# A change to a kernel

A Trainium2 kernel in raw Bass. Each change is traced through the code before it is run; then its result is given, and at the end why.

## The inputs

From the reference program:

~~~python
kernel_name = 'mk_adaln_d1_jaxref_r8_40161d'
_drawn_inputs = setup_inputs
def setup_inputs(seed: int=0):
    np.random.seed(seed)
    _w = jnp.asarray
    def _L0_attn_setup():
        import jax, jax.numpy as jnp
        import numpy as np
        B, L, E, H = (4, 128, 128, 16)
        D = E // H
        SPARSITY = 0.4
        NEG_INF = jnp.float32(-1e+30)
        key = jax.random.key(seed)
        ks = jax.random.split(key, 8)
        s = 0.02
        return {'hidden_states': jax.random.normal(ks[0], (B, L, E), jnp.float32), 'qkv_w': jax.random.normal(ks[1], (3 * E, E), jnp.float32) * s, 'qkv_b': jax.random.normal(ks[2], (3 * E,), jnp.float32) * s, 'r_w1': jax.random.normal(ks[3], (E // 4, E), jnp.float32) * s, 'r_b1': jax.random.normal(ks[4], (E // 4,), jnp.float32) * s, 'r_w2': jax.random.normal(ks[5], (H, E // 4), jnp.float32) * s, 'r_b2': jax.random.normal(ks[6], (H,), jnp.float32) * s}
    _L0_attn_in = _L0_attn_setup()
    def _L0_ffn_setup():
        import jax, jax.numpy as jnp
        import numpy as np
        B, T, D, E = (4, 128, 128, 8)
        HD = 4 * D
        key = jax.random.key(seed)
        k1, k2, k3, k4 = jax.random.split(key, 4)
        std = 0.5 * D ** (-0.5)
        bound = 3.0 ** 0.5 * std
        x = jax.random.normal(k1, (B, T, D), dtype=jnp.float32)
        router_w = jax.random.normal(k2, (E, D), dtype=jnp.float32) * 0.02
        expert_fc = jax.random.uniform(k3, (E, D, HD), dtype=jnp.float32, minval=-bound, maxval=bound)
        expert_proj = jax.random.normal(k4, (E, D, HD), dtype=jnp.float32) * 0.02
        return {'x': x, 'router_w': router_w, 'expert_fc': expert_fc, 'expert_proj': expert_proj}
    _L0_ffn_in = _L0_ffn_setup()
    _L0_c = _w((lambda *s: np.random.randn(*s).astype(np.float32) * 0.05)(1, 128))
    _L0_wmod = _w((lambda *s: np.random.randn(*s).astype(np.float32) * 0.05)(128, 6 * 128) * 128 ** (-0.5))
    _d = {'L0_attn_hidden_states': _L0_attn_in['hidden_states'], 'L0_attn_qkv_w': _L0_attn_in['qkv_w'], 'L0_attn_qkv_b': _L0_attn_in['qkv_b'], 'L0_attn_r_w1': _L0_attn_in['r_w1'], 'L0_attn_r_b1': _L0_attn_in['r_b1'], 'L0_attn_r_w2': _L0_attn_in['r_w2'], 'L0_attn_r_b2': _L0_attn_in['r_b2'], 'L0_ffn_router_w': _L0_ffn_in['router_w'], 'L0_ffn_expert_fc': _L0_ffn_in['expert_fc'], 'L0_ffn_expert_proj': _L0_ffn_in['expert_proj'], 'L0_c': _L0_c, 'L0_wmod': _L0_wmod}
    _x0 = _d['L0_attn_hidden_states']
    _d['L0_attn_hidden_states'] = jax.random.normal(jax.random.fold_in(jax.random.key(seed), 1), (1, 2048, 128), dtype=_x0.dtype)
    del _x0
    return _d
def setup_inputs(seed=0):
    import zlib
    import numpy as np
    out = dict(_drawn_inputs(seed))
    spreads = {}
    factors = {'L0_attn_qkv_w': 8.0,
     'L0_attn_qkv_b': 8.0,
     'L0_attn_r_w1': 8.0,
     'L0_attn_r_b1': 8.0,
     'L0_attn_r_w2': 8.0}
    for name, (base, spread) in spreads.items():
        noise = np.random.default_rng([zlib.crc32(name.encode()), seed]).standard_normal(out[name].shape)
        drawn = base * np.exp(spread * noise) if base else spread * noise
        out[name] = jnp.asarray(drawn.astype(out[name].dtype))
    for name, factor in factors.items():
        out[name] = (out[name] * factor).astype(out[name].dtype)
    return out
~~~

## The kernel

This version passes the check below. Parts that the changes do not touch are left out, as marked.

~~~python
import itertools
from contextlib import ExitStack
import concourse.bass as bass
from concourse import mybir
P = 128
F32 = mybir.dt.float32
BF16 = mybir.dt.bfloat16
FP16 = mybir.dt.float16
I32 = mybir.dt.int32
U32 = mybir.dt.uint32
ALU = mybir.AluOpType
ACT = mybir.ActivationFunctionType
AX = mybir.AxisListType
L = 2048
E = 128
# ... lines 16 to 18 left out
NT = L // P
NP = H // 2
# ... lines 21 to 24 left out
BLOCKS = 7
SHARED = 3
STEPS = 13
# ... lines 28 to 31 left out
PARTS = 3
# ... lines 33 to 40 left out
for after, kind in ((60, "turn_k"), (54, "turn_m_even"), (22, "turn_m_odd"), (9, "index"), (5, "turn_o")):
    UNITS.insert(after + 1, kind)
RING = 3
NE = 8
HD = 4 * E
SLOT_TILES = NT + NE
assert len(UNITS) % RING == 0
ROUNDS = 11
CHUNKS = 8
CT = L // CHUNKS
def constants():
# ... lines 52 to 61 left out
    add = np.zeros((P, NP, STEPS))
# ... lines 63 to 88 left out
def build(nc, x, w_q, w_kv, b_q, b_kv, w_r1, b_r1, w_r2, b_r2, c_col, wmod, w_route, w_fc, w_proj, const, out):
# ... lines 90 to 93 left out
    slots_dram = nc.dram_tensor("slots_dram", (SLOT_TILES * P, E), F32, kind="Internal").ap()
    y_dram = nc.dram_tensor("y_dram", (SLOT_TILES * P, E), F32, kind="Internal").ap()
    with ExitStack() as ctx:
        def sb(name, shape, dt=F32):
            return ctx.enter_context(nc.sbuf_tensor(name, shape, dt))
        def ps(name, shape, dt=F32):
            return ctx.enter_context(nc.psum_tensor(name, shape, dt))
        def sem(name):
            return ctx.enter_context(nc.semaphore(name))
        X = sb("X", [P, NT, E])
        C = sb("C", [P, NCONST])
        WQ = sb("WQ", [P, E])
        WKV = sb("WKV", [P, 2 * E])
        WR1 = sb("WR1", [P, RH])
# ... lines 108 to 114 stand in the diff
        csig = sb("csig", [P, 1])
        silu = sb("silu", [P, 1])
# ... lines 117 to 122 stand in the diff
        mv = sb("mv", [P, NT, 2])
        std = sb("std", [P, NT])
        rstd = sb("rstd", [P, NT])
        XN = sb("XN", [P, NT, E])
        HT = sb("HT", [P, SLOT_TILES * P])
        H1 = sb("H1", [P, 512])
        R0 = sb("R0", [P, CT])
        R = sb("R", [P, CT])
        QBUF = sb("QBUF", [P, 3 * L + PARTS * L // 2])
        QF = QBUF[:, 0:L]
        QR = QBUF[:, L:3 * L].rearrange("p (a l) -> p a l", a=2)
        QP = QBUF[:, 3 * L:].bitcast(BF16).rearrange("p (a l) -> p a l", a=PARTS)
        WE = QBUF[:, 0:NE * 2 * HD].rearrange("p (n c) -> p n c", n=NE)
        KV = sb("KV", [P, NT, 2 * E])
# ... lines 137 to 144 left out
        tot = sb("tot", [P, 2])
        offs = sb("offs", [P, 4])
# ... lines 147 to 149 left out
        place16 = sb("place16", [P, P], FP16)
# ... lines 151 to 160 left out
        KS = sb("KS", [P, 2, STEPS, 64], BF16)
        RS = sb("RS", [P, 2, P], BF16)
        VS = sb("VS", [P, 2, STEPS, 32])
        KTM = sb("KTM", [P, 2, STEPS * P], BF16)
        KTE = sb("KTE", [P, 2, STEPS * P], BF16)
        QSM = sb("QSM", [P, 2, L], BF16)
        QSE = sb("QSE", [P, 2, L], BF16)
        identb = sb("identb", [P, P], BF16)
# ... lines 169 to 172 left out
        PR = sb("PR", [P, 2, L])
        work = PR[:, :, :].rearrange("p a (n c) -> p (a n) c", c=CT)
        jnk3 = work[:, 0:3, :]
        SG, SE, W1, W2, W3, W4, W5 = [work[:, 3 + n, :] for n in range(7)]
        posI, rI, aI = [work[:, 10 + n, :].bitcast(I32) for n in range(3)]
        OS = sb("OS", [P, 512])
        REC = sb("REC", [P, 4, 4, 2])
        AT = sb("AT", [P, NT, E])
        gate = sb("gate", [P, 2, E])
        gsign = sb("gsign", [P, 2, E])
        gabs = sb("gabs", [P, 2, E])
        gneg = sb("gneg", [P, 2, E])
        one_cb = sb("one_cb", [P, 1])
        WROUTE = sb("WROUTE", [P, NE])
        lowerb = sb("lowerb", [P, P], BF16)
        onesb = sb("onesb", [P, P], BF16)
        zeros = sb("zeros", [P, E])
# ... lines 190 to 194 left out
        CUM = sb("CUM", [P, 1 + NE * NT])
# ... lines 196 to 205 left out
        X2 = X[:, :, :]
        GAT, XN2 = [ABUF[:, L * n:L * (n + 1)].rearrange("p (t e) -> p t e", e=E) for n in range(2)]
        WB = QSM[:, :, :].bitcast(F32)
        RELU = QSE[:, :, :].bitcast(F32)
        RL, R2 = RELU[:, 0, :].rearrange("p (a c) -> p a c", a=2), RELU[:, 1, :].rearrange("p (a c) -> p a c", a=2)
        WFC, WPROJ = WB[:, :, 0:HD], WB[:, :, HD:]
        YG = XN[:, :, :]
        HS = KV[:, :, :].rearrange("p t c -> p (t c)")[:, 0:SLOT_TILES * P].rearrange("p (t e) -> p t e", e=E)
        H2T = AT[:, :, :].rearrange("p t e -> p (t e)")
        YS = PR[:, :, :].rearrange("p a c -> p (a c)")[:, 0:SLOT_TILES * P].rearrange("p (t e) -> p t e", e=E)
# ... lines 216 to 222 stand in the diff
            return SC[:, pos % RING, :].bitcast(BF16)
        def cc(name):
            a, b = at[name]
            return C[:, a:b]
        ident, same_head, before = cc("ident"), cc("same_head"), cc("before")
        token, blocks, row_add, steps = cc("token"), cc("blocks"), cc("row_add"), cc("steps")
        dve_step = sem("dve_step")
# ... lines 230 to 236 stand in the diff
        silu_ready = sem("silu_ready")
        mod_done = sem("mod_done")
        mod_ready = sem("mod_ready")
# ... lines 240 to 243 left out
        ht_ready = sem("ht_ready")
# ... lines 245 to 251 left out
        kv_ready = sem("kv_ready")
        qpart_a = sem("qpart_a")
        qpart_p = sem("qpart_p")
# ... lines 255 to 259 left out
        pos_done = sem("pos_done")
# ... lines 261 to 276 left out
        init_pool = sem("init_pool")
        init_dve = sem("init_dve")
# ... lines 279 to 307 left out
        slots_zero = sem("slots_zero")
        gate_ready = sem("gate_ready")
# ... lines 310 to 341 left out
        x_t = x[0].rearrange("(t p) e -> p t e", p=P)
        out_t = out[0].rearrange("(t p) e -> p t e", p=P)
        kv_t = kv_dram.rearrange("(t p h) d -> p t (h d)", p=P, h=H)
        LEAD_UNITS = list(range(36)) + ["turn_m_even"] + list(range(36, LEAD))
# ... lines 346 to 365 stand in the diff
                    for row, n in ((0, 3), (3, 2), (5, 1)):
                        sp.dma_start(dst[64 * e + D * row:64 * e + D * (row + n), par, :],
                                     src[0:D * n, :]).then_inc(loaded, 16)
            def m_rows(i, par, e):
                sp.wait_ge([mt_even, mt_odd][e], i + 1)
                dst = QSE[64 * e + KROWS:64 * e + SROWS, par, :].rearrange("a (t q) -> a t q", q=P)
                sp.dma_start(dst, MT[:, e, :]).then_inc([mrow_even, mrow_odd][e], 16)
            def feed(i, b):
                if has(i, 1):
                    if has(i, -1):
                        sp.wait_ge(st_filled, 2 * STEPS * i)
                    load_q(QSE, i + 1, 1 - b, [qse_even, qse_odd][1 - b])
                m_rows(i, b, 1)
                if has(i, 2):
                    sp.wait_ge(s_filled, SUNITS * (i + 1))
# ... lines 381 to 396 left out
            sp.wait_ge(scattered, 16 * NT)
            slots_t = slots_dram.rearrange("(t p) e -> p t e", p=P)
            y_t = y_dram.rearrange("(t p) e -> p t e", p=P)
            sp.dma_start(HS[:, :, :], slots_t).then_inc(slots_in, 16)
            for q in range(SLOT_TILES // 4):
                sp.wait_ge(y_ready, 4 * q + 4)
                sp.dma_start(y_t[:, 4 * q:4 * q + 4, :], YS[:, 4 * q:4 * q + 4, :]).then_inc(y_out, 16)
            for g in range(4):
                sp.wait_ge(out_ready, g + 1)
                sp.dma_start(out_t[:, 4 * g:4 * g + 4, :], GAT[:, 4 * g:4 * g + 4, :]).then_inc(out_in, 16)
            sp.wait_ge(out_in, 64)
            sp.wait_ge(slots_zero, 16)
        @block.gpsimd
# ... lines 410 to 421 stand in the diff
                nc.gpsimd.memset(KS[:, b, :, KROWS:SROWS], 1.0).then_inc(pool_step, 1)
                pool.wait_ge(pool_step, next_step())
                nc.gpsimd.tensor_copy(KS[:, b, 6, KROWS:SROWS], holds.to_broadcast([P, PARTS])).then_inc(pool_step, 1)
# ... lines 425 to 428 left out
                pool.wait_ge(pool_step, next_step())
                nc.gpsimd.tensor_copy(VS[0:64, b, 6, D:D + 1], holds[0:64, :]).then_inc(pool_step, 1)
# ... lines 431 to 442 stand in the diff
                pool.sem_inc(paced, 1)
                nc.gpsimd.tensor_copy(rP[:, :], rF[:, :, bass.ds(2 * i, 1)].rearrange("p t a -> p (t a)"))\
# ... lines 445 to 447 left out
                for t in range(NT):
                    last = nc.gpsimd.tensor_scalar(A1[:, b, 0, t, :], place16[:, :], rP[:, t:t + 1], None, ALU.is_equal)
                last.then_inc(onehot_ready, 1)
# ... lines 451 to 524 left out
            pool.wait_ge(gate_ready, 1)
            pool.wait_ge(o_norm, 2 * NP)
            for g in range(4):
                nc.gpsimd.tensor_tensor(GAT[:, 4 * g:4 * g + 4, :], AT[:, 4 * g:4 * g + 4, :],
                                        gate[:, 0:1, :].to_broadcast([P, 4, E]), ALU.mult).then_inc(gated, 1)
            pool.wait_ge(slot_ready, 1)
            pool.wait_ge(slots_zero, 16)
            for t in range(NT):
                pool.indirect_dma_start(
                    slots_dram, bass.IndirectOffsetOnAxis(ap=slot[:, t:t + 1].bitcast(U32), axis=0), XN2[:, t, :], None,
                    bounds_check=SLOT_TILES * P - 1, oob_is_err=False).then_inc(scattered, 16)
            pool.wait_ge(y_out, 4 * SLOT_TILES)
            for t in range(NT):
                pool.indirect_dma_start(
                    YG[:, t, :], None, y_dram, bass.IndirectOffsetOnAxis(ap=slot[:, t:t + 1].bitcast(U32), axis=0),
# ... lines 540 to 547 stand in the diff
            act.dma_start(WQ[:, :], w_q).then_inc(w_in, 16)
            act.dma_start(WKV[:, :], w_kv).then_inc(w_in, 16)
# ... lines 550 to 576 stand in the diff
            nc.scalar.activation(R0[:, :], SC[:, 1, 0:CT], ACT.Sigmoid, bias=BR2[:, 0:1]).then_inc(score0, 1)
            act.wait_ge(score0, 1)
            nc.scalar.activation(junk[:, :], R0[:, :], ACT.Sigmoid).then_inc(score0, 1)
            for g in range(4):
                act.wait_ge(q_done, g + 1)
                src = ST[:, g // 2, 512 * (g % 2):512 * (g % 2) + 512]
                nc.scalar.activation(QF[:, 512 * g:512 * g + 512], src, ACT.Identity, bias=BQ[:, 0:1])\
# ... lines 584 to 595 stand in the diff
                act.wait_ge(ktr_done, i + 1)
                nc.scalar.activation(KTM[64:128, b, 6 * P:13 * P], bank16(pos)[64:128, 0:7 * P], ACT.Copy)\
                    .then_inc(kt_odd, 1)
            def copy_o(i):
                act.wait_ge(pv_done, STEPS * (i + 1))
                if has(i, -1):
# ... lines 602 to 609 stand in the diff
                act.wait_ge(idx_mm, i - 1)
                nc.scalar.activation(rA[:, :], rF[:, :, bass.ds(2 * i + 1, 1)].rearrange("p t a -> p (t a)"), ACT.Copy)\
                    .then_inc(rA_ready, 1)
                nc.scalar.activation(BP[:, b, :, :], B1[:, bass.ds(2 * i, 2), :, :].rearrange("p e t c -> p e (t c)"),
                                     ACT.Copy).then_inc(bp_ready, 1)
                act.wait_ge(rA_ready, i - 1)
            def distances(i, b, t):
                nc.scalar.activation(apart[:, t, :], place16[:, :], ACT.Abs, scale=-1.0,
                                     bias=rA[:, t:t + 1]).then_inc(apart_ready, 1)
            def onehot_of_distances(i, b):
                act.wait_ge(apart_ready, NT * (i - 1))
                act.wait_ge(idx_mm, i - 1)
                nc.scalar.activation(A1[:, b, 1, :, :], apart[:, :, :], ACT.Relu, scale=-1.0, bias=ones[:, 0:1])\
                    .then_inc(onehot_odd, 1)
            act.wait_ge(onehot_ready, 4)
            take_columns(2, 0)
# ... lines 626 to 631 stand in the diff
                    for half in range(2):
                        act.wait_ge(st_filled, halves_before + 2 * s + half + 1)
                        if has(i, -1) or s >= 2:
                            act.wait_ge(pv_done, steps_before + s - 1)
                        nc.scalar.activation(PR[:, (b + s) % 2, 1024 * half:1024 * half + 1024], ST[:, half, :], ACT.Exp,
# ... lines 637 to 669 left out
            nc.scalar.activation(LE[:, 1, :], LE[:, 0, :], ACT.Exp).then_inc(exp2_done, 1)
# ... lines 671 to 676 left out
            def relu(n, b):
# ... lines 678 to 680 left out
                nc.scalar.activation(RL[:, b, :], SC[:, b, :], ACT.Relu).then_inc(relu_done, 1)
            def y_out_of_psum(n, b):
                act.wait_ge(down_done, n + 1)
                nc.scalar.activation(YS[:, bass.ds(n, 1), :].rearrange("p a e -> p (a e)"), ST[:, b, 0:E], ACT.Copy)\
# ... lines 685 to 688 left out
            with act.Fori(2, SLOT_TILES - 1, 2) as n:
# ... lines 690 to 692 left out
                y_out_of_psum(n, 0)
            y_out_of_psum(SLOT_TILES - 1, 1)
# ... lines 695 to 757 stand in the diff
            v.tensor_scalar(cand[:, 0, :], steps[:, 0:4], 0.5, None, ALU.add).then_inc(dve_step, 1)
            dve.wait_ge(dve_step, next_step())
            for r in range(ROUNDS):
                for k in range(3):
                    v.tensor_scalar(jnk3[:, k, :], R[:, :], cand[:, r, k + 1:k + 2], None, ALU.is_ge, ALU.add,
                                    accum_out=cnt[:, r, k:k + 1]).then_inc(search_dve, 1)
                if r + 1 <= ROUNDS:
                    v.tensor_scalar(etab[:, r, :], steps[:, 4 * (r + 1):4 * (r + 2)], cand[:, r, 0:1], None,
                                    ALU.add).then_inc(dve_step, 1)
# ... lines 767 to 771 left out
                v.scalar_tensor_tensor(cand[:, r + 1, :], nge[:, r:r + 1].to_broadcast([P, 4]),
                                       2.0 ** -4 * 4.0 ** -r, etab[:, r, :], ALU.mult, ALU.add).then_inc(dve_step, 1)
                dve.wait_ge(dve_step, next_step())
            T = cand[:, ROUNDS, 0:1]
            v.tensor_scalar(GT[:, :], R[:, :], T, None, ALU.is_gt, ALU.add, accum_out=tot[:, 0:1])\
                .then_inc(sel_pe, 1)
            v.tensor_scalar(EQ[:, :], R[:, :], T, None, ALU.is_equal, ALU.add, accum_out=tot[:, 1:2])\
                .then_inc(sel_pe, 1)
            dve.wait_ge(sel_pe, 2)
            v.tensor_tensor_scan(SG[:, :], ones[:, 0:1].to_broadcast([P, CT]), GT[:, :], 0.0, ALU.mult, ALU.add)\
                .then_inc(dve_step, 1)
            dve.wait_ge(dve_step, next_step())
            v.tensor_tensor_scan(SE[:, :], ones[:, 0:1].to_broadcast([P, CT]), EQ[:, :], 0.0, ALU.mult, ALU.add)\
# ... lines 785 to 791 stand in the diff
            v.tensor_tensor(need[:, 1:2], need[:, 0:1], offs[:, 1:2], ALU.subtract).then_inc(dve_step, 1)
            dve.wait_ge(dve_step, next_step())
            v.scalar_tensor_tensor(W1[:, :], SE[:, :], need[:, 1:2], EQ[:, :], ALU.is_le, ALU.mult)\
                .then_inc(dve_step, 1)
            dve.wait_ge(dve_step, next_step())
            v.tensor_tensor(W2[:, :], GT[:, :], W1[:, :], ALU.add).then_inc(dve_step, 1)
            dve.wait_ge(dve_step, next_step())
            v.tensor_scalar(W3[:, :], SE[:, :], offs[:, 1:2], need[:, 0:1], ALU.add, ALU.min).then_inc(dve_step, 1)
            dve.wait_ge(dve_step, next_step())
            v.scalar_tensor_tensor(W4[:, :], SG[:, :], offs[:, 0:1], W3[:, :], ALU.add, ALU.add).then_inc(dve_step, 1)
            dve.wait_ge(dve_step, next_step())
            v.tensor_scalar(W5[:, :], W4[:, :], cc("gap_from"), float(GAP), ALU.is_gt, ALU.mult).then_inc(dve_step, 1)
            dve.wait_ge(dve_step, next_step())
            v.tensor_tensor(W3[:, :], W4[:, :], W5[:, :], ALU.add).then_inc(dve_step, 1)
            dve.wait_ge(dve_step, next_step())
            v.scalar_tensor_tensor(W1[:, :], W3[:, :], -1.0 - NOT_KEPT, W2[:, :], ALU.add, ALU.mult)\
                .then_inc(dve_step, 1)
# ... lines 809 to 815 stand in the diff
            v.tensor_single_scalar(aI[:, :], posI[:, :], 7, ALU.logical_shift_right).then_inc(dve_step, 1)
# ... lines 817 to 819 left out
            def index(i, b, pos):
# ... lines 821 to 823 left out
                v.scalar_tensor_tensor(idx[:, b, :], bank(pos)[:, 0:STEPS], float(H),
                                       row_add[:, bass.ds(STEPS * i, STEPS)],
                                       ALU.mult, ALU.add).then_inc(idx_ready, 1)
# ... lines 827 to 832 left out
            def split_max(i, b, e):
                k = 5 * (2 * i + e)
                dve.wait_ge(s_reduced, SUNITS * i + 32 * (e + 1))
                v.tensor_reduce(NM[:, 0, 0:NT], MXU[:, b, 32 * e:32 * e + 32].rearrange("p (n two) -> p n two", two=2),
                                AX.X, ALU.max, negate=True).then_inc(m_chain, 1)
# ... lines 838 to 852 left out
            def copy_kt(i, b, pos):
                dve.wait_ge(ktr_done, i + 1)
                v.tensor_copy(KTM[0:64, b, 0:7 * P], bank16(pos)[0:64, 0:7 * P]).then_inc(kt_even, 1)
# ... lines 856 to 873 left out
            def onehot(i, b):
                for e in range(2):
                    for t in range(NT):
                        last = v.tensor_scalar(A1[:, b, e, t, :], place16[:, :], rF[:, t, 2 * i + e:2 * i + e + 1],
                                               None, ALU.is_equal)
                last.then_inc(onehot_ready, 1)
            def columns(h0, h1):
# ... lines 881 to 886 left out
                last = v.tensor_tensor(B1[:, h0:h1, :, :], B0[:, h0:h1, :, :],
# ... lines 888 to 1056 left out
            def square(n, b):
# ... lines 1058 to 1060 left out
                v.tensor_tensor(R2[:, b, :], RL[:, b, :], RL[:, b, :], ALU.mult).then_inc(sq_done, 1)
# ... lines 1062 to 1073 left out
            for g in range(4):
                dve.wait_ge([y_back_0, y_back_1, y_back_2, y_back_3][g], 16 * 4)
                t4 = slice(4 * g, 4 * g + 4)
                v.tensor_tensor(H2T.rearrange("p (t e) -> p t e", e=E)[:, t4, :], YG[:, t4, :],
                                gate[:, 1:2, :].to_broadcast([P, 4, E]), ALU.mult).then_inc(tail_step, 1)
                dve.wait_ge(tail_step, next_tail())
                v.tensor_tensor(GAT[:, t4, :], H2T.rearrange("p (t e) -> p t e", e=E)[:, t4, :], X2[:, t4, :],
                                ALU.add).then_inc(out_ready, 1)
        @block.tensor
        def _(pe):
# ... lines 1084 to 1090 stand in the diff
                last = mm(OP[:, P + P * a:2 * P + P * a], silu_b[:, :], WMOD[:, P * c:P * c + P], start=True, stop=True)
            last.then_inc(mod_done, 1)
            for g in range(4):
                for t in range(4 * g, 4 * g + 4):
                    pe.wait_ge(xn_ready, t + 1)
# ... lines 1096 to 1101 stand in the diff
            last.then_inc(h1_done, 1)
            pe.wait_ge(wr2_in, 16 * 8)
# ... lines 1104 to 1135 stand in the diff
                if has(i, -2):
                    pe.wait_ge(onehot_odd, i - 1)
                    pe.wait_ge(bp_ready, i - 1)
                for e in range(2):
                    for t in range(NT):
                        cols = BP[:, b, e, BLOCKS * t:BLOCKS * (t + 1)] if has(i, -2) else B1[:, 2 * i + e, t, :]
                        last = mm(bank(pos)[:, 6 * e:6 * e + BLOCKS], A1[:, b, e, t, :], cols,
                                  start=(e == 0 and t == 0), stop=(e == 1 and t == NT - 1), skip_group_check=True)
                last.then_inc(idx_mm, 1)
            def turn_k(i, b, pos):
                pe.wait_ge(prep_ready, i + 1)
                pe.sem_inc(turning, 1)
                for s in range(STEPS):
                    col = STEP_COLUMN[s]
                    if s <= 6:
                        o = bank16(pos)[0:64, P * col:P * col + P]
                        last = nc.tensor.transpose(o, RS[:, b, 0:64] if s == 6 else KS[:, b, s, :], identb[:, :])
                    if s >= 6:
                        o = bank16(pos)[64:128, P * (col - 6):P * (col - 6) + P]
                        last = nc.tensor.transpose(o, RS[:, b, 64:128] if s == 6 else KS[:, b, s, :], identb[:, :])
                last.then_inc(ktr_done, 1)
            def turn_m(i, e, pos):
                pe.wait_ge([m_split_even, m_split_odd][e], i + 1)
                pe.sem_inc(turning, 1)
                nc.tensor.transpose(bank16(pos)[0:PARTS * NT, 0:P], SM[:, e, :, :].rearrange("p a t -> p (a t)"),
                                    identb[:, :]).then_inc([mtr_even, mtr_odd][e], 1)
            def turn_o(i, pos):
                pe.wait_ge(o_copied, i + 1)
                for q in range(4):
                    last = nc.tensor.transpose(bank(pos)[:, P * q:P * q + P], OS[:, P * q:P * q + P], ident)
                last.then_inc(otr_done, 1)
# ... lines 1167 to 1195 left out
            def scores(i, b, s, c, halves_before):
# ... lines 1197 to 1202 left out
                last = mm(ST[:, half, 512 * (c % 2):512 * (c % 2) + 512], KTE[0:rows, b, P * col:P * col + P],
# ... lines 1204 to 1206 left out
            def weigh_v(i, b, s, halves_before):
# ... lines 1208 to 1212 left out
                for g in range(4):
                    last = mm(OP[32 * g:32 * g + 32, :], VS[:, b, s, :], PR[:, (b + s) % 2, 512 * g:512 * g + 512],
                              start=(s == 0), stop=(s == STEPS - 1))
                last.then_inc(pv_done, 1)
# ... lines 1217 to 1250 left out
                            pe.wait_ge(kt_even, i + 2)
                        score_tile(i + 1, 1 - b, u - SUNITS, pos)
# ... lines 1253 to 1258 stand in the diff
            pe.wait_ge(idx_ready, 2)
            pe.wait_ge(qsm_even, 16 * 6)
# ... lines 1261 to 1275 left out
            def pair(i, b):
# ... lines 1277 to 1280 left out
                if not has(i, -1):
                    pe.wait_ge(init_dve, 1)
# ... lines 1283 to 1309 left out
            for g in range(4):
                for t in range(4 * g, 4 * g + 4):
                    pe.wait_ge(xn2_ready, t + 1)
                    c0 = 512 * (g % 2) + P * (t % 4)
                    last = nc.tensor.transpose(ST[:, g // 2, c0:c0 + P], XN2[:, t, :], ident)
                last.then_inc(xt2_done, 1)
            for t in range(NT):
                pe.wait_ge(h2_ready, t // 4 + 1)
                last = mm(OP[:, NE * t:NE * t + NE], H2T[:, P * t:P * t + P], WROUTE[:, :], start=True, stop=True)
# ... lines 1319 to 1323 left out
            for q in range((SLOT_TILES + 3) // 4):
                if q >= 2:
                    pe.wait_ge(hst_ready, q - 1)
                for t in range(4 * q, min(4 * q + 4, SLOT_TILES)):
                    c0 = P * (t % 4)
                    last = nc.tensor.transpose(ST[:, q % 2, c0:c0 + P], HS[:, t, :], ident)
                last.then_inc(hst_done, 1)
            pe.wait_ge(hst_ready, (SLOT_TILES + 3) // 4)
            def up(n, b):
# ... lines 1333 to 1335 left out
                for c in range(4):
                    last = mm(SC[:, b, P * c:P * c + P], WFC[:, b, P * c:P * c + P], HT[:, bass.ds(n * P, P)],
                              start=True, stop=True)
                last.then_inc(up_done, 1)
            def down(n, b):
# ... lines 1341 to 1344 left out
                for c in range(4):
                    last = mm(ST[:, b, 0:E], R2[:, b, P * c:P * c + P], WPROJ[:, b, P * c:P * c + P],
                              start=(c == 0), stop=(c == 3))
                last.then_inc(down_done, 1)
# ... lines 1349 to 1358 left out
def kernel(**inputs):
    import numpy as np
    import concourse.bacc as bacc
    from concourse.bass_utils import run_bass_kernel_spmd
    g = {k: np.asarray(v) for k, v in inputs.items()}
    w = g["L0_attn_qkv_w"].T.reshape(E, 3, H, D)
    b = g["L0_attn_qkv_b"].reshape(3, H, D)
    table, _ = constants()
    arrays = {
        "x": g["L0_attn_hidden_states"],
# ... lines 1369 to 1375 stand in the diff
        "b_r2": np.tile(g["L0_attn_r_b2"], CHUNKS).reshape(P, 1),
        "c_col": g["L0_c"].reshape(E, 1),
        "wmod": g["L0_wmod"],
        "w_route": g["L0_ffn_router_w"].T,
        "w_fc": g["L0_ffn_expert_fc"],
        "w_proj": g["L0_ffn_expert_proj"].transpose(0, 2, 1).reshape(NE, 4, P, E).transpose(0, 2, 1, 3)
        .reshape(NE, P, HD),
# ... lines 1383 to 1391 left out
~~~

## The check

Each version is built for the chip and then run in the instruction-level simulator with its race detector on. The run must end, and the outputs must be finite and agree with the reference within bounds. A version can fail by a data race, a semaphore race, a deadlock, NaN or inf, wrong values, a read of memory that it has not written, or a refusal by the build. The simulator fills memory that was never written with NaN and refuses most reads of bytes that still belong to an earlier tile.

## Change 1, to the kernel above

~~~diff
--- before.py
+++ after.py
@@ -108,7 +108,7 @@
         WR2 = sb("WR2", [P, 2, P])
         WMOD = sb("WMOD", [P, 6 * E])
         BQ = sb("BQ", [P, 1])
-        BKV = sb("BKV", [1, 2 * E])
+        BKV = sb("BKV", [P, 2 * E])
         BR1 = sb("BR1", [P, 1])
         BR2 = sb("BR2", [P, 1])
         ccol = sb("ccol", [P, 1])
@@ -117,6 +117,7 @@
         silu_b = sb("silu_b", [P, P])
         ones = sb("ones", [P, P])
         eps = sb("eps", [P, 1])
+        warmed = sb("warmed", [P, 1])
         mod_col = sb("mod_col", [P, 6])
         one_ca = sb("one_ca", [P, 1])
         stats = sb("stats", [P, NT, 6])
@@ -216,7 +217,7 @@
         ST = ps("ST", [P, 2, 1024])
         SC = ps("SC", [P, RING, 512])
         OP = ps("OP", [P, 512])
-        MI = SC[:, 2, :]
+        MP, MI = SC[:, 1, :], SC[:, 2, :]
         def bank(pos):
             return SC[:, pos % RING, :]
         def bank16(pos):
@@ -230,7 +231,10 @@
         pool_step = sem("pool_step")
         tail_step = sem("tail_step")
         const_in = sem("const_in")
-        x_in = sem("x_in")
+        x_in = [sem(f"x_in_{g}") for g in range(4)]
+        mod_in = sem("mod_in")
+        kv_biased = sem("kv_biased")
+        warm = sem("warm")
         w_in = sem("w_in")
         wr2_zero = sem("wr2_zero")
         wr2_in = sem("wr2_in")
@@ -346,20 +350,18 @@
         KT1_POS = len(LEAD_UNITS) % RING
         @block.sync
         def _(sp):
-            sp.dma_start(X[:, 0:4, :], x_t[:, 0:4, :]).then_inc(x_in, 16)
+            for g in range(4):
+                sp.dma_start(X[:, 4 * g:4 * g + 4, :], x_t[:, 4 * g:4 * g + 4, :]).then_inc(x_in[g], 16)
             sp.dma_start(C[:, :], const).then_inc(const_in, 16)
-            for g in range(1, 4):
-                sp.wait_ge(x_in, 16 * g)
-                sp.dma_start(X[:, 4 * g:4 * g + 4, :], x_t[:, 4 * g:4 * g + 4, :]).then_inc(x_in, 16)
             sp.wait_ge(qpart_a, 2)
             sp.wait_ge(qpart_p, 2)
             sp.wait_ge(q_ready, 8)
             for part in range(PARTS):
                 sp.dma_start(q_parts_dram[:, part, :, :], QP[:, part, :]).then_inc(qparts_out, 16)
-            sp.wait_ge(kv_ready, NT // 2)
+            sp.wait_ge(kv_biased, NT // 2)
             sp.dma_start(kv_t, KV[:, :, :]).then_inc(kv_out, 16)
             sp.wait_ge(qparts_out, 16 * PARTS)
-            sp.wait_ge(init_dve, 1)
+            sp.wait_ge(init_pool, 5)
             def load_q(dst, i, par, loaded):
                 for e in range(2):
                     src = q_parts_dram[bass.ds(2 * i + e, 1), :, :, :].rearrange("h a d l -> (h a d) l")
@@ -410,12 +412,16 @@
         def _(pool):
             next_step = itertools.count(1).__next__
             nc.gpsimd.memset(WR2[:, :, :], 0.0).then_inc(wr2_zero, 1)
+            nc.gpsimd.memset(zeros[:, :], 0.0).then_inc(wr2_zero, 1)
             nc.gpsimd.memset(KS[:, :, :, :], 0.0).then_inc(pool_step, 1)
             pool.wait_ge(pool_step, next_step())
             nc.gpsimd.memset(VS[:, :, :, :], 0.0).then_inc(pool_step, 1)
             pool.wait_ge(pool_step, next_step())
             nc.gpsimd.memset(RS[:, :, :], 0.0).then_inc(init_pool, 1)
             nc.gpsimd.memset(G[:, :, :, :], 0.0).then_inc(init_pool, 1)
+            nc.gpsimd.memset(KTM[:, :, :], 0.0).then_inc(init_pool, 1)
+            nc.gpsimd.memset(QSM[:, :, :], 0.0).then_inc(init_pool, 1)
+            nc.gpsimd.memset(QSE[:, :, :], 0.0).then_inc(init_pool, 1)
             pool.wait_ge(const_in, 16)
             holds = cc("holds")
             for b in range(2):
@@ -431,12 +437,22 @@
                 pool.wait_ge(pool_step, next_step())
                 nc.gpsimd.tensor_copy(VS[64:128, b, 6, 16 + D:16 + D + 1], holds[64:128, :]).then_inc(pool_step, 1)
                 pool.wait_ge(pool_step, next_step())
+            pool.wait_ge(w_in, 16 * 8)
+            def add_bias(n):
+                pool.wait_ge(kv_ready, n + 1)
+                kv2 = KV[:, 2 * n:2 * n + 2, :]
+                nc.gpsimd.tensor_tensor(kv2, kv2, BKV[:, :].rearrange("p (a c) -> p a c", a=1).to_broadcast([P, 2, 2 * E]),
+                                        ALU.add).then_inc(kv_biased, 1)
             pool.wait_ge(q_ready, 8)
             nc.gpsimd.tensor_tensor(QR[:, 0, :], QF[:, :], QP[:, 0, :], ALU.subtract).then_inc(qpart_p, 1)
+            for n in range(3):
+                add_bias(n)
             pool.wait_ge(qpart_a, 1)
             nc.gpsimd.tensor_tensor(QR[:, 1, :], QR[:, 0, :], QP[:, 1, :], ALU.subtract).then_inc(qpart_p, 1)
+            for n in range(3, NT // 2):
+                add_bias(n)
             pool.wait_ge(kv_out, 16)
-            pool.wait_ge(init_pool, 2)
+            pool.wait_ge(init_pool, 5)
             def onehot(i, b):
                 pool.wait_ge(idx_mm, i - 1)
                 pool.wait_ge(prep_ready, i)
@@ -540,8 +556,8 @@
                     bounds_check=SLOT_TILES * P - 1, oob_is_err=False).then_inc([y_back_0, y_back_1, y_back_2, y_back_3][t // 4], 16)
         @block.scalar
         def _(act):
-            act.dma_start(ccol[:, :], c_col).then_inc(w_in, 16)
-            act.dma_start(WMOD[:, :], wmod).then_inc(w_in, 16)
+            act.dma_start(ccol[:, :], c_col).then_inc(mod_in, 16)
+            act.dma_start(WMOD[:, :], wmod).then_inc(mod_in, 16)
             act.dma_start(WR1[:, :], w_r1).then_inc(w_in, 16)
             act.dma_start(BR1[:, :], b_r1).then_inc(w_in, 16)
             act.dma_start(BR2[:, :], b_r2).then_inc(w_in, 16)
@@ -550,27 +566,28 @@
             act.dma_start(BQ[:, :], b_q).then_inc(w_in, 16)
             act.dma_start(BKV[:, :], b_kv).then_inc(w_in, 16)
             act.dma_start(WROUTE[:, :], w_route).then_inc(w_in, 16)
-            act.wait_ge(wr2_zero, 1)
+            act.wait_ge(wr2_zero, 2)
             for j in range(4):
                 for s in range(2):
                     c0 = 32 * j + H * s
                     act.dma_start(WR2[32 * j:32 * j + RH, s, c0:c0 + H], w_r2).then_inc(wr2_in, 16)
-            act.wait_ge(w_in, 16 * 10)
+            act.wait_ge(mod_in, 32)
             nc.scalar.activation(csig[:, :], ccol[:, :], ACT.Sigmoid).then_inc(silu_ready, 1)
-            act.wait_ge(init_dve, 1)
-            act.dma_start(slots_dram.rearrange("(t p) e -> p t e", p=P),
-                          zeros[:, :].rearrange("p (a e) -> p a e", a=1).to_broadcast([P, SLOT_TILES, E]))\
-               .then_inc(slots_zero, 16)
             for g in range(4):
                 act.wait_ge(stats_ready, 8 * g + 8)
                 nc.scalar.activation(std[:, 4 * g:4 * g + 4], mv[:, 4 * g:4 * g + 4, 1], ACT.Sqrt,
                                      bias=eps[:, 0:1]).then_inc(std_ready, 1)
+            nc.scalar.activation(warmed[:, 0:1], ccol[:, :], ACT.Sigmoid).then_inc(warm, 1)
+            act.dma_start(slots_dram.rearrange("(t p) e -> p t e", p=P),
+                          zeros[:, :].rearrange("p (a e) -> p a e", a=1).to_broadcast([P, SLOT_TILES, E]))\
+               .then_inc(slots_zero, 16)
             act.wait_ge(mod_ready, 2)
             for g in range(4):
                 act.wait_ge(xt_done, g + 1)
                 nc.scalar.activation(HT[:, 512 * g:512 * g + 512], ST[:, g // 2, 512 * (g % 2):512 * (g % 2) + 512],
                                      ACT.Identity, bias=mod_col[:, 0:1], scale=one_ca[:, 0:1])\
                     .then_inc(ht_ready, 1)
+            act.wait_ge(w_in, 16 * 8)
             act.wait_ge(h1_done, 1)
             nc.scalar.activation(H1[:, :], SC[:, 0, :], ACT.Relu, bias=BR1[:, 0:1]).then_inc(h1_ready, 1)
             act.wait_ge(logit_done, 1)
@@ -584,12 +601,15 @@
                     .then_inc(q_ready, 1)
                 nc.scalar.activation(QP[:, 0, 512 * g:512 * g + 512], src, ACT.Identity, bias=BQ[:, 0:1])\
                     .then_inc(q_ready, 1)
+            act.wait_ge(warm, 1)
+            nc.scalar.activation(warmed[:, 0:1], ccol[:, :], ACT.Exp).then_inc(warm, 1)
             for n in range(NT // 2):
                 act.wait_ge(kv_done, n + 1)
                 nc.scalar.activation(KV[:, 2 * n:2 * n + 2, :].rearrange("p t c -> p (t c)"),
                                      [OP[:, :], MI][n % 2], ACT.Copy).then_inc(kv_ready, 1)
-            act.wait_ge(qpart_p, 1)
-            nc.scalar.activation(QP[:, 1, :], QR[:, 0, :], ACT.Copy).then_inc(qpart_a, 1)
+                if n == 2:
+                    act.wait_ge(qpart_p, 1)
+                    nc.scalar.activation(QP[:, 1, :], QR[:, 0, :], ACT.Copy).then_inc(qpart_a, 1)
             act.wait_ge(qpart_p, 2)
             nc.scalar.activation(QP[:, 2, :], QR[:, 1, :], ACT.Copy).then_inc(qpart_a, 1)
             def copy_kt(i, b, pos):
@@ -602,8 +622,6 @@
                     act.wait_ge(otr_done, i)
                 nc.scalar.activation(OS[:, :], OP[:, :], ACT.Copy).then_inc(o_copied, 1)
             KT_STEP = UNITS.index("turn_k") * STEPS // len(UNITS)
-            copy_kt(0, 0, 2)
-            copy_kt(1, 1, KT1_POS)
             def take_columns(i, b):
                 if has(i, -3):
                     act.wait_ge(onehot_odd, i - 2)
@@ -626,6 +644,8 @@
             for t in range(NT):
                 distances(2, 0, t)
             onehot_of_distances(2, 0)
+            copy_kt(0, 0, 2)
+            copy_kt(1, 1, KT1_POS)
             def weights(i, b):
                 steps_before, halves_before = product(act, STEPS, i), product(act, 2 * STEPS, i)
                 for s in range(STEPS):
@@ -695,63 +715,64 @@
         @block.vector
         def _(dve):
             v = nc.vector
-            dve.wait_ge(const_in, 16)
             next_step = itertools.count(1).__next__
             v.memset(ones[:, :], 1.0).then_inc(dve_step, 1)
             dve.wait_ge(dve_step, next_step())
             v.memset(eps[:, :], EPS).then_inc(dve_step, 1)
             dve.wait_ge(dve_step, next_step())
-            v.memset(zeros[:, :], 0.0).then_inc(dve_step, 1)
-            dve.wait_ge(dve_step, next_step())
-            v.memset(onesb[:, :], 1.0).then_inc(dve_step, 1)
-            dve.wait_ge(dve_step, next_step())
-            v.memset(CUM[:, 0:1], 0.0).then_inc(dve_step, 1)
-            dve.wait_ge(dve_step, next_step())
-            v.tensor_copy(lowerb[:, :], cc("lower")).then_inc(dve_step, 1)
-            dve.wait_ge(dve_step, next_step())
-            v.memset(QSM[:, :, :], 0.0).then_inc(dve_step, 1)
-            dve.wait_ge(dve_step, next_step())
-            v.memset(KTM[:, :, :], 0.0).then_inc(dve_step, 1)
-            dve.wait_ge(dve_step, next_step())
-            v.memset(QSE[:, :, :], 0.0).then_inc(dve_step, 1)
-            dve.wait_ge(dve_step, next_step())
-            v.tensor_copy(place16[:, :], cc("place")).then_inc(dve_step, 1)
-            dve.wait_ge(dve_step, next_step())
-            v.tensor_copy(identb[:, :], ident).then_inc(init_dve, 1)
-            dve.wait_ge(silu_ready, 1)
-            v.tensor_tensor(silu[:, :], ccol[:, :], csig[:, :], ALU.mult).then_inc(dve_step, 1)
-            dve.wait_ge(dve_step, next_step())
-            v.tensor_scalar(silu_b[:, :], ones[:, :], silu[:, 0:1], None, ALU.mult).then_inc(silu_ready, 1)
-            dve.wait_ge(mod_done, 1)
-            v.tensor_copy(mod_col[:, :], OP[:, 0:6]).then_inc(mod_ready, 1)
-            dve.wait_ge(mod_ready, 1)
-            v.tensor_scalar(one_ca[:, :], mod_col[:, 1:2], 1.0, None, ALU.add).then_inc(mod_ready, 1)
-            v.tensor_scalar(one_cb[:, :], mod_col[:, 4:5], 1.0, None, ALU.add).then_inc(dve_step, 1)
-            dve.wait_ge(dve_step, next_step())
-            g_ps = OP[:, P:3 * P]
-            g2 = "p a e -> p (a e)"
-            v.tensor_scalar(gsign[:, :, :].rearrange(g2), g_ps, 0.0, 2.0, ALU.is_ge, ALU.mult).then_inc(dve_step, 1)
-            dve.wait_ge(dve_step, next_step())
-            v.tensor_scalar(gneg[:, :, :].rearrange(g2), g_ps, -1.0, 0.25, ALU.mult, ALU.max).then_inc(dve_step, 1)
-            dve.wait_ge(dve_step, next_step())
-            v.tensor_tensor(gabs[:, :, :].rearrange(g2), g_ps, gneg[:, :, :].rearrange(g2), ALU.max)\
-                .then_inc(dve_step, 1)
-            dve.wait_ge(dve_step, next_step())
-            v.scalar_tensor_tensor(gate[:, :, :], gsign[:, :, :], -1.0, gabs[:, :, :], ALU.add, ALU.mult)\
-                .then_inc(gate_ready, 1)
-            for g in range(4):
-                dve.wait_ge(x_in, 16 * (g + 1))
+            def statistics(g):
+                dve.wait_ge(x_in[g], 16)
                 for t in range(4 * g, 4 * g + 4):
                     v.bn_stats(stats[:, t, :], X[:, t, :]).then_inc(stats_ready, 1)
                 for t in range(4 * g, 4 * g + 4):
                     dve.wait_ge(stats_ready, 8 * g + t - 4 * g + 1)
                     v.bn_aggr(mv[:, t, :], stats[:, t, :]).then_inc(stats_ready, 1)
+            def normalize1(g):
                 dve.wait_ge(std_ready, g + 1)
                 v.reciprocal(rstd[:, 4 * g:4 * g + 4], std[:, 4 * g:4 * g + 4]).then_inc(dve_step, 1)
                 dve.wait_ge(dve_step, next_step())
                 for t in range(4 * g, 4 * g + 4):
                     v.tensor_scalar(XN[:, t, :], X[:, t, :], mv[:, t, 0:1], rstd[:, t:t + 1], ALU.subtract,
                                     ALU.mult).then_inc(xn_ready, 1)
+            statistics(0)
+            dve.wait_ge(silu_ready, 1)
+            v.tensor_tensor(silu[:, :], ccol[:, :], csig[:, :], ALU.mult).then_inc(dve_step, 1)
+            dve.wait_ge(dve_step, next_step())
+            v.tensor_scalar(silu_b[:, :], ones[:, :], silu[:, 0:1], None, ALU.mult).then_inc(silu_ready, 1)
+            statistics(1)
+            normalize1(0)
+            statistics(2)
+            normalize1(1)
+            statistics(3)
+            normalize1(2)
+            dve.wait_ge(mod_done, 1)
+            v.tensor_copy(mod_col[:, :], OP[:, 0:6]).then_inc(mod_ready, 1)
+            dve.wait_ge(mod_ready, 1)
+            v.tensor_scalar(one_ca[:, :], mod_col[:, 1:2], 1.0, None, ALU.add).then_inc(mod_ready, 1)
+            normalize1(3)
+            v.tensor_scalar(one_cb[:, :], mod_col[:, 4:5], 1.0, None, ALU.add).then_inc(dve_step, 1)
+            dve.wait_ge(dve_step, next_step())
+            g_ps = OP[:, P:3 * P]
+            g2 = "p a e -> p (a e)"
+            v.tensor_scalar(gsign[:, :, :].rearrange(g2), g_ps, 0.0, 2.0, ALU.is_ge, ALU.mult).then_inc(dve_step, 1)
+            dve.wait_ge(dve_step, next_step())
+            v.tensor_scalar(gneg[:, :, :].rearrange(g2), g_ps, -1.0, 0.25, ALU.mult, ALU.max).then_inc(dve_step, 1)
+            dve.wait_ge(dve_step, next_step())
+            v.tensor_tensor(gabs[:, :, :].rearrange(g2), g_ps, gneg[:, :, :].rearrange(g2), ALU.max)\
+                .then_inc(dve_step, 1)
+            dve.wait_ge(dve_step, next_step())
+            v.scalar_tensor_tensor(gate[:, :, :], gsign[:, :, :], -1.0, gabs[:, :, :], ALU.add, ALU.mult)\
+                .then_inc(gate_ready, 1)
+            v.memset(onesb[:, :], 1.0).then_inc(dve_step, 1)
+            dve.wait_ge(dve_step, next_step())
+            v.memset(CUM[:, 0:1], 0.0).then_inc(dve_step, 1)
+            dve.wait_ge(dve_step, next_step())
+            dve.wait_ge(const_in, 16)
+            v.tensor_copy(lowerb[:, :], cc("lower")).then_inc(dve_step, 1)
+            dve.wait_ge(dve_step, next_step())
+            v.tensor_copy(place16[:, :], cc("place")).then_inc(dve_step, 1)
+            dve.wait_ge(dve_step, next_step())
+            v.tensor_copy(identb[:, :], ident).then_inc(init_dve, 1)
             dve.wait_ge(score0, 2)
             v.tensor_scalar(R[:, :], junk[:, :], 0.5, None, ALU.max).then_inc(dve_step, 1)
             dve.wait_ge(dve_step, next_step())
@@ -785,7 +806,7 @@
                 .then_inc(dve_step, 1)
             dve.wait_ge(dve_step, next_step())
             dve.wait_ge(pos_done, 1)
-            v.tensor_copy(offs[:, :], MI[:, 0:4]).then_inc(dve_step, 1)
+            v.tensor_copy(offs[:, :], MP[:, 0:4]).then_inc(dve_step, 1)
             dve.wait_ge(dve_step, next_step())
             v.tensor_scalar(need[:, 0:1], offs[:, 2:3], -1.0, float(KEEP), ALU.mult, ALU.add).then_inc(dve_step, 1)
             dve.wait_ge(dve_step, next_step())
@@ -809,7 +830,7 @@
             dve.wait_ge(dve_step, next_step())
             v.tensor_scalar(W5[:, :], W1[:, :], NOT_KEPT, None, ALU.add).then_inc(pos_ready, 1)
             dve.wait_ge(pos_done, 2)
-            v.tensor_copy(posI[:, :], MI[:, 0:CT]).then_inc(dve_step, 1)
+            v.tensor_copy(posI[:, :], MP[:, 0:CT]).then_inc(dve_step, 1)
             dve.wait_ge(dve_step, next_step())
             v.tensor_single_scalar(rI[:, :], posI[:, :], P - 1, ALU.bitwise_and).then_inc(dve_step, 1)
             dve.wait_ge(dve_step, next_step())
@@ -1084,7 +1105,6 @@
             mm = nc.tensor.matmul
             pe.wait_ge(const_in, 16)
             pe.wait_ge(silu_ready, 2)
-            pe.wait_ge(init_dve, 1)
             for c in range(6):
                 last = mm(OP[:, c:c + 1], WMOD[:, P * c:P * c + P], silu[:, :], start=True, stop=True)
             for a, c in ((0, 2), (1, 5)):
@@ -1096,6 +1116,7 @@
                     last = nc.tensor.transpose(ST[:, g // 2, 512 * (g % 2) + P * (t % 4):512 * (g % 2) + P * (t % 4) + P],
                                                XN[:, t, :], ident)
                 last.then_inc(xt_done, 1)
+            pe.wait_ge(w_in, 16 * 8)
             for j in range(4):
                 pe.wait_ge(ht_ready, j + 1)
                 last = mm(SC[32 * j:32 * j + RH, 0, :], WR1[:, :], HT[:, 512 * j:512 * j + 512], start=True, stop=True)
@@ -1104,32 +1125,33 @@
             pe.wait_ge(h1_ready, 1)
             mm(SC[:, 1, 0:CT], WR2[:, 0, :], H1[:, 0:CT], start=True, stop=False)
             mm(SC[:, 1, 0:CT], WR2[:, 1, :], H1[:, CT:2 * CT], start=False, stop=True).then_inc(logit_done, 1)
-            for g in range(4):
+            pe.wait_ge(gate_ready, 1)
+            def q_chunk(g):
                 mm(ST[:, g // 2, 512 * (g % 2):512 * (g % 2) + 512], WQ[:, :], HT[:, 512 * g:512 * g + 512],
                    start=True, stop=True).then_inc(q_done, 1)
-            pe.wait_ge(gate_ready, 1)
             def kv(n):
                 if n >= 2:
                     pe.wait_ge(kv_ready, n - 1)
                 to = [OP[:, :], MI][n % 2]
                 for t in range(2):
-                    o = to[:, 2 * E * t:2 * E * t + 2 * E]
-                    mm(o, ones[0:1, :], BKV[0:1, :], start=True, stop=False)
-                    last = mm(o, HT[:, P * (2 * n + t):P * (2 * n + t) + P], WKV[:, :], start=False, stop=True)
+                    last = mm(to[:, 2 * E * t:2 * E * t + 2 * E], HT[:, P * (2 * n + t):P * (2 * n + t) + P], WKV[:, :],
+                              start=True, stop=True)
                 last.then_inc(kv_done, 1)
             pe.wait_ge(score0, 2)
             for r in range(ROUNDS):
                 pe.wait_ge(search_dve, 3 * (r + 1))
                 mm(SC[:, r % 2, 0:3], same_head, cnt[:, r, :], start=True, stop=True).then_inc(search_pe, 1)
-                if r < NT // 2:
-                    kv(r)
-            pe.wait_ge(kv_ready, NT // 2)
+                if r < 4:
+                    q_chunk(r)
+                else:
+                    kv(r - 4)
             pe.wait_ge(sel_pe, 2)
-            mm(MI[:, 0:2], before, tot[:, :], start=True, stop=True)
-            mm(MI[:, 2:4], same_head, tot[:, :], start=True, stop=True).then_inc(pos_done, 1)
+            mm(MP[:, 0:2], before, tot[:, :], start=True, stop=True)
+            mm(MP[:, 2:4], same_head, tot[:, :], start=True, stop=True).then_inc(pos_done, 1)
+            kv(NT // 2 - 1)
             pe.wait_ge(pos_ready, 1)
             for u in range(2):
-                last = nc.tensor.transpose(MI[:, P * u:P * u + P], W5[:, P * u:P * u + P], ident)
+                last = nc.tensor.transpose(MP[:, P * u:P * u + P], W5[:, P * u:P * u + P], ident)
             last.then_inc(pos_done, 1)
             def index_mm(i, b, pos):
                 pe.wait_ge(onehot_ready, i + 3 if has(i, -1) else 2)
@@ -1253,6 +1275,8 @@
             index_mm(0, 0, 0)
             pe.wait_ge(pos_ready, 3)
             index_mm(1, 1, 1)
+            pe.wait_ge(kv_ready, NT // 2)
+            pe.wait_ge(init_dve, 1)
             turn_k(0, 0, 2)
             pe.wait_ge(kt_odd, 1)
             pe.wait_ge(kt_even, 1)
@@ -1369,7 +1393,7 @@
         "w_q": w[:, 0].reshape(E, E),
         "w_kv": w[:, 1:].transpose(0, 2, 1, 3).reshape(E, 2 * E),
         "b_q": b[0].reshape(E, 1),
-        "b_kv": b[1:].transpose(1, 0, 2).reshape(1, 2 * E),
+        "b_kv": np.tile(b[1:].transpose(1, 0, 2).reshape(1, 2 * E), (P, 1)),
         "w_r1": g["L0_attn_r_w1"].T,
         "b_r1": np.tile(g["L0_attn_r_b1"], 4).reshape(P, 1),
         "w_r2": g["L0_attn_r_w2"].T,
~~~

### Trace

**Step 1. Hunks in order.**
- Buffers: `BKV` becomes [P, 2E]; `warmed` is added.
- PSUM: `MP` = SC bank 1 takes over the position results; `MI` = SC bank 2 stays for kv.
- Semaphores: `x_in` becomes four; `mod_in`, `kv_biased` and `warm` are new.
- Sync: four x loads without waits; `kv_biased` gates the KV store; `init_pool` 5 replaces `init_dve` 1.
- Pool: memsets of `zeros`, `KTM`, `QSM`, `QSE`; `add_bias`; waits for 5.
- Scalar: split load waits, slot zeroing later, `warmed` activations, a copy at n == 2, `copy_kt(0/1)` moved later.
- Vector: `statistics`/`normalize1` interleaved, constants later, `MP` reads.
- Tensor: `init_dve` wait moved, `w_in` wait, q chunks and kv inside the search, no bias matmul, positions in `MP`.
- Host: `b_kv` tiled to P rows.

**Step 2. Are the load counts right?** On `w_in` there remain WR1, BR1, BR2, WQ, WKV, BQ, BKV, WROUTE: eight, so 128. ccol and WMOD give `mod_in` 32. Scalar waits for 128 before reading BR1, Tensor before WR1, Pool before BKV. WMOD reaches Tensor through `mod_in` 32, then `silu_ready` 1, then 2. Each threshold is a full total, so partial DMA increments cannot satisfy it early. Each `x_in[g]` has one DMA and a wait for 16.

**Step 3. Vector start.** The first reads of C on this queue are `cc("lower")`, `cc("place")` and `ident`, after the moved `const_in` wait. `ones` and `eps` come first. Counts on `dve_step`: ones 1, eps 2, silu 3, reciprocals 4, 5, 6, and every later increment keeps its paired wait. In `statistics(1)` the first aggregate waits for 9, which is 8 from group 0 plus its own first `bn_stats`. Scalar's Sqrt 0 waits for 8 and `normalize1(0)` for `std_ready` 1. Group 3 uses 32 and 4.

**Step 4. Can that start deadlock?** Vector waits for `mod_done` after `normalize1(2)`. Tensor needs only `const_in` and `silu_ready` 2 for it, both earlier. Scalar waits for `mod_ready` 2 after four Sqrt calls, whose statistics precede that point on Vector. `normalize1(3)` then needs `std_ready` 4, already issued. Tensor's transposes reach `xn_ready` 16. The order is acyclic.

**Step 5. `OP`.** Modulation columns and gates are read by Vector up to `gate_ready`. Tensor's next write to OP is `kv(0)`, behind `pe.wait_ge(gate_ready, 1)`. Nothing overlaps there.

**Step 6. Search loop.** For r = 0..3, `q_chunk` writes ST banks 0..3. Earlier contents were read by the HT activations, and Tensor has waited for `ht_ready` 4. For r = 4..10, `kv(0)`..`kv(6)` run; `kv(7)` follows the position matmuls: eight in all. `kv(2)` waits for `kv_ready` 1 before reusing OP, `kv(3)` for 2 before MI, `kv(7)` for 6, which is `kv(5)` out of MI. Search results sit in banks 0 and 1, never 2.

**Step 7. Does `MP` collide with bank 1's other users?** Round 9 is the last search round there; `sel_pe` 2 comes from Vector after all rounds. `offs` is read after `pos_done` 1, and the transposes rewrite the bank after `pos_ready` 1, issued later on Vector with `dve_step` waits between. During the `offs` read Tensor may run `kv(7)`, in bank 2. `posI` is read after `pos_done` 2; the next write to bank 1 is `index_mm(1, 1, 1)`, behind `pos_ready` 3 and one-hots derived from `posI`. Bank order holds.

**Step 8. Bank 2.** `turn_k(0, 0, 2)` overwrites MI. The removed wait is restored as `pe.wait_ge(kv_ready, NT // 2)` directly ahead of it, and `init_dve` for `identb` stands beside it.

**Step 9. Pool and Scalar cycle?** Scalar finishes q (`q_ready` 8), copies n = 0, 1, 2, then waits for `qpart_p` 1. Pool raises that straight after `q_ready` 8, then biases 0, 1, 2 on `kv_ready` 1..3. Copy 2 is issued before Scalar's wait, so neither waits on the other. Pool takes `qpart_a` 1, raises `qpart_p` to 2, biases 3..7; Scalar copies the rest and takes `qpart_p` 2. Pool's read of `QR[:, 0, :]` is ordered after its own write through Scalar's round trip.

**Step 10. Bias values.** `add_bias(n)` reads KV after `kv_ready` n + 1 and BKV after `w_in`; all operands are SBUF, so the ban on GpSimd in PSUM is respected. All 128 partitions of BKV are filled by the tiled host array. The store waits for `kv_biased` 8, so no unbiased rows leave. Each kv matmul is now one start/stop group over disjoint columns; no partial sum depends on bits cleared by its neighbour, which fits the Trainium skill's PSUM page.

**Step 11. Moved memsets.** `zeros` is covered by `wr2_zero` 2 on Scalar before its DMA. QSM and QSE are first filled by sync DMAs after `init_pool` 5, which is exactly RS, G, KTM, QSM, QSE. KTM is written by `copy_kt` after `ktr_done`, which needs `prep_ready`; Pool waits for `init_pool` 5 before its gather-side work. The `prep_ready` increment is left out.

**Step 12. `warmed`.** The second write waits for `warm` 1, and ccol arrived with `mod_in`. Nothing reads the result.

**Step 13. Moved `copy_kt`.** Is there a cycle with Tensor, which waits for `kt_odd` 1 after `turn_k(0)`? Ahead of it Scalar now waits for `onehot_ready` 4, `idx_mm` 1, `rA_ready` 1 and `apart_ready` 16. `idx_mm` 1 comes from `index_mm(0)`, before `turn_k`, and the other two are its own. `index_mm(1)` itself needs `onehot_ready` 4 (i + 3), also before `turn_k`. No cycle.

**Step 14. What did the old order imply?** `ktr_done` 2 stood ahead of `take_columns(2, 0)` and implied `pos_ready` 3. Its reads of `B1[:, 4:6]` and rF now rest on `onehot_ready` 4 and `idx_mm` 1. A1 slot 0 is free after `idx_mm` 1. The order of the `columns` calls relative to the fourth increment is left out, as is any alias of `apart`; the printed lines show no violation.

**Step 15. Weighing.** No printed line gives a race, cycle or wrong value. The riskiest new access is Scalar's early read of B1, guarded by `act.wait_ge(onehot_ready, 4)`; next is position traffic in bank 1, closed by `pe.wait_ge(sel_pe, 2)` and `pe.wait_ge(pos_ready, 1)`. The forecast is a pass, with residual doubt on the unseen order of `columns`.

Verdict before the run: it passes the check (chance of passing: 77 in 100).

### Result

The version passed the check.

## Why change 1 passed

A near version failed with a data race:

~~~text
RaceCondition: Single-core race (core 0)
READ(WR1) without proper synchronization with prior op WRITE(WR1) that updates w_in to 16, but this READ only waited on w_in >= 0. The prior op is SDMA packets on HWDGE queue of Activation (qActDynamicHW) engines 0,1,2,3,4,5,6,7,8,9,10,11,12,13,14,15 (#2 on engine 0).
Prior Instruction I-1046 : ACT DMACopy out=[dt.float32@WR1_set:[[32, 128], [1, 32]]] in=[dt.float32@in_w_r1_set:[[32, 128], [1, 32]]] queue=qActDynamicHW mode=Copy oob_is_err=True cce_op=AluOpType.bypass single_packet=False ant_dge_precooked=True  update:S[w_in]+=16
[cut]
~~~

From that version to this one:

~~~diff
--- before.py
+++ after.py
@@ -438,4 +438,5 @@
                 nc.gpsimd.tensor_copy(VS[64:128, b, 6, 16 + D:16 + D + 1], holds[64:128, :]).then_inc(pool_step, 1)
                 pool.wait_ge(pool_step, next_step())
+            pool.wait_ge(w_in, 16 * 8)
             def add_bias(n):
                 pool.wait_ge(kv_ready, n + 1)
@@ -1116,4 +1117,5 @@
                                                XN[:, t, :], ident)
                 last.then_inc(xt_done, 1)
+            pe.wait_ge(w_in, 16 * 8)
             for j in range(4):
                 pe.wait_ge(ht_ready, j + 1)
~~~

The easiest place to break is the load of `WR1`. Before the change Scalar held `act.wait_ge(w_in, 16 * 10)` ahead of `csig`, and Tensor waited for `silu_ready`, so every load counted on `w_in`, `WR1` among them, had landed before any matmul.

The change leaves Scalar only `act.wait_ge(mod_in, 32)` there and moves its `w_in` wait behind the HT activations. Those activations raise `ht_ready`, so `pe.wait_ge(ht_ready, j + 1)` says nothing about `WR1`.

The line that keeps it right is Tensor's own `pe.wait_ge(w_in, 16 * 8)` before the `mm` that reads `WR1`. Eight DMAs of 16 give 128, the full total. The near version lacked it, and the message names that pair: READ(WR1) with `w_in >= 0` against I-1046, which updates `w_in`.

The other added wait, on Pool before `BKV`, is not named by the message. Scalar passes its `w_in` wait before it raises `kv_ready`, so Pool's read seems ordered without it; a version lacking only that wait was not run.

The deciding rule comes from the code and the message: the read needs a wait that follows the load's increment. The DMA page adds that only the full increment means that the data landed. A missing wait could give stale weights on a chip, not run.

The trace in hindsight. The forecast was right. Step 2 decided it: eight loads on `w_in` make 128, and Tensor waits for that before `WR1`. It did not say why Tensor needs its own wait, namely that `ht_ready` is raised before Scalar's `w_in` wait.

Steps 11 and 14 rested on left-out lines: the `prep_ready` increment, the order of the `columns` calls and a possible alias of `apart`. The pass shows no fault there in the simulator. It leaves timing on a chip open.

To carry over. When a shared load wait on one engine is split or moved later, check each other engine that relied on it through a semaphore chain: the signal it now waits for may be raised before the moved wait, and then it needs its own wait for the full count, or a wait for a signal raised after the moved wait.
